# A change to a kernel

A Trainium2 kernel in raw Bass. Each change is traced through the code before it is run; then its result is given, and at the end why.

## The inputs

From the reference program:

~~~python
kernel_name = 'mk_seq_preln_d1_jaxref_r4_332231'
_drawn_inputs = setup_inputs
def setup_inputs(seed: int=0):
    np.random.seed(seed)
    _w = jnp.asarray
    def _L0_attn_setup():
        import jax, jax.numpy as jnp
        import numpy as np
        B, S, QD = (2, 1024, 512)
        H, D = (32, 64)
        INNER = H * D
        key = jax.random.key(seed)
        ks = jax.random.split(key, 6)
        scale = 1.0 / np.sqrt(QD)
        return {'hidden_states': jax.random.normal(ks[0], (B, S, QD), dtype=jnp.float32), 'Wq': jax.random.normal(ks[1], (QD, INNER), dtype=jnp.float32) * scale, 'Wk': jax.random.normal(ks[2], (QD, INNER), dtype=jnp.float32) * scale, 'Wv': jax.random.normal(ks[3], (QD, INNER), dtype=jnp.float32) * scale, 'Wo': jax.random.normal(ks[4], (INNER, QD), dtype=jnp.float32) * (1.0 / np.sqrt(INNER)), 'bo': jax.random.normal(ks[5], (QD,), dtype=jnp.float32) * 0.01}
    _L0_attn_in = _L0_attn_setup()
    def _L0_ffn_setup():
        import jax, jax.numpy as jnp
        import numpy as np
        E, TOP_K, D, H = (8, 2, 512, 352)
        B, S = (2, 512)
        key = jax.random.key(seed)
        ks = jax.random.split(key, 8)
        x = jax.random.normal(ks[0], (B, S, D), dtype=jnp.float32)
        gate_w = jax.random.normal(ks[1], (E, D), dtype=jnp.float32) * (1.0 / np.sqrt(D))
        gate_b = jax.random.normal(ks[2], (E,), dtype=jnp.float32) * 0.01
        bias = jnp.zeros((E,), dtype=jnp.float32)
        w1 = jax.random.normal(ks[3], (E, H, D), dtype=jnp.float32) * (1.0 / np.sqrt(D))
        b1 = jax.random.normal(ks[4], (E, H), dtype=jnp.float32) * 0.01
        w2 = jax.random.normal(ks[5], (E, D, H), dtype=jnp.float32) * (1.0 / np.sqrt(H))
        b2 = jax.random.normal(ks[6], (E, D), dtype=jnp.float32) * 0.01
        return {'x': x, 'gate_w': gate_w, 'gate_b': gate_b, 'bias': bias, 'w1': w1, 'b1': b1, 'w2': w2, 'b2': b2}
    _L0_ffn_in = _L0_ffn_setup()
    _d = {'L0_attn_hidden_states': _L0_attn_in['hidden_states'], 'L0_attn_Wq': _L0_attn_in['Wq'], 'L0_attn_Wk': _L0_attn_in['Wk'], 'L0_attn_Wv': _L0_attn_in['Wv'], 'L0_attn_Wo': _L0_attn_in['Wo'], 'L0_attn_bo': _L0_attn_in['bo'], 'L0_ffn_gate_w': _L0_ffn_in['gate_w'], 'L0_ffn_gate_b': _L0_ffn_in['gate_b'], 'L0_ffn_bias': _L0_ffn_in['bias'], 'L0_ffn_w1': _L0_ffn_in['w1'], 'L0_ffn_b1': _L0_ffn_in['b1'], 'L0_ffn_w2': _L0_ffn_in['w2'], 'L0_ffn_b2': _L0_ffn_in['b2']}
    _x0 = _d['L0_attn_hidden_states']
    _d['L0_attn_hidden_states'] = jax.random.normal(jax.random.fold_in(jax.random.key(seed), 1), (1, 2048, 512), dtype=_x0.dtype)
    del _x0
    return _d
def setup_inputs(seed=0):
    import zlib
    import numpy as np
    out = dict(_drawn_inputs(seed))
    spreads = {'L0_ffn_bias': (0.0, 0.1)}
    factors = {'L0_ffn_b1': 8.0, 'L0_ffn_b2': 8.0}
    for name, (base, spread) in spreads.items():
        noise = np.random.default_rng([zlib.crc32(name.encode()), seed]).standard_normal(out[name].shape)
        drawn = base * np.exp(spread * noise) if base else spread * noise
        out[name] = jnp.asarray(drawn.astype(out[name].dtype))
    for name, factor in factors.items():
        out[name] = (out[name] * factor).astype(out[name].dtype)
    return out
~~~

## The kernel

This version passes the check below. Parts that the changes do not touch are left out, as marked.

~~~python
from contextlib import ExitStack
import concourse.bass as bass
from concourse import mybir
F32 = mybir.dt.float32
F32R = mybir.dt.float32r
BF16 = mybir.dt.bfloat16
F16 = mybir.dt.float16
I32 = mybir.dt.int32
U16 = mybir.dt.uint16
U32 = mybir.dt.uint32
ALU = mybir.AluOpType
ACT = mybir.ActivationFunctionType
AX_X = mybir.AxisListType.X
ds = bass.ds
P = 128
T = 2048
D = 512
INNER = 2048
HD = 64
NT = T // P
FB = D // P
CW = 512
# ... lines 23 to 27 left out
H = 352
EH = E * H
HB = 3
HR = H - 2 * P
W1T = EH // P
NS = T * 2 // P + E - 1
TW = NS + 1
# ... lines 35 to 40 left out
KB = 1024
BASE = 16512
def block_kernel(nc, x, Wq, Wk, Wv, Wo, bo, gate_w, gate_b, gbias, w1, b1, w2, b2, out):
    xnT_dram = nc.dram_tensor("xnT_dram", (NT, P, D), F32, kind="Internal").ap()
    xr_dram = nc.dram_tensor("xr_dram", (ZEROED * P, 2 * D), U16, kind="Internal").ap()
    meta_dram = nc.dram_tensor("meta_dram", (MROWS * P, 2), F32, kind="Internal").ap()
    meta_rows = meta_dram.rearrange("(r p) v -> r (p v)", p=P)
    def sb(name, cols, at, dt=F32, parts=P):
        assert at + (2 if dt in (BF16, F16, U16) else 4) * cols <= 229344 - BASE, name
        return nc.alloc_sbuf_tensor_at(name, [parts, cols], dt, offset=BASE + at)
# ... lines 51 to 88 left out
    xp = sb("xp", 2 * D, 178 * KB, U16)
    xp_last = sb("xp_last", 2 * D, 180 * KB, U16)
# ... lines 91 to 93 left out
    M0 = 200 * KB
    ident = sb("ident", P, M0)
    ones = sb("ones", P, M0 + 512, F32R)
    neg_ident = sb("neg_ident", P, M0 + 512, F32R)
    bd_hi = sb("bd_hi", P, M0 + 1024, F32R)
    bd_lo = sb("bd_lo", P, M0 + 2048, F32R)
    bo_b = sb("bo_b", D, M0 + 3072)
    scores = sb("scores", E, M0 + 5120)
    top8 = sb("top8", E, M0 + 5152)
    topi8 = sb("topi8", E, M0 + 5184, U32)
    gb_b = sb("gb_b", E, M0 + 5760)
    gb2_b = sb("gb2_b", E, M0 + 5792)
    b1_in = sb("b1_in", H, 172 * KB, parts=E)
    gw_in = sb("gw_in", D, 174 * KB, parts=E)
    gwT = sb("gwT", FB * E, M0 + 5216)
    nrec = sb("nrec", 2 * HC, M0 + 5344)
    scores_pe = sb("scores_pe", E, M0 + 5408)
    xn2T = sb("xn2T", D, 201 * KB)
    b2_in = sb("b2_in", P, 174 * KB - 512, parts=FB * E)
    eps = sb("eps", 1, M0 + 5824)
    warm = sb("warm", 1, M0 + 5632)
    st6 = sb("st6", 6, M0 + 5856)
    mv = sb("mv", 2, M0 + 5888)
    rs = sb("rs", 5, M0 + 5920)
    nrm = sb("nrm", 3 * HC, M0 + 5952)
    top = sb("top", NT * E, M0 + 6048)
    topi = sb("topi", NT * E, M0 + 6560, U32)
    slot_token = sb("slot_token", TW, M0 + 7072, I32)
    slot_gate = sb("slot_gate", TW, M0 + 7232)
    tile_expert = sb("tile_expert", TW, M0 + 7392, I32)
    b1T = sb("b1T", HB * E, M0 + 7552)
    b2T = sb("b2T", FB * E, M0 + 7712)
    zero = sb("zero", D, 198 * KB)
    zero16 = sb("zero16", D, 198 * KB + 512, U16)
    w1_hi = sb("w1_hi", FB * EH, 0, F32R)
    w1_lo = sb("w1_lo", FB * EH, 44 * KB, F32R)
    w2_hi = sb("w2_hi", E * HB * D, 88 * KB, F32R)
    w2_lo = sb("w2_lo", E * HB * D, 136 * KB, F32R)
    w1_at = [(n * KB) for n in (152, 154, 156, 158, 190, 192, *range(104, 122, 2), 134, 136, 194, 182, 184, 186, 188)]
    w1_in = [sb(f"w1_in{k}", D, w1_at[k]) for k in range(W1T)]
    W2C = H + 1
    W2M = 156 * KB - 192
    w2_at = [122 * KB, 122 * KB + 5664, W2M + 5664, W2M, W2M + 2 * 5664, W2M + 3 * 5664,
# ... lines 137 to 143 stand in the diff
        at_ = used[0]
        used[0] += -(-(2 if dt is BF16 else 4) * cols // 32) * 32
        assert used[0] <= R2 + 4 * KB
        return sb(name, cols, at_, dt)
    iota_e = small_sb("iota_e", E)
    iota_j = small_sb("iota_j", TW)
    k128 = small_sb("k128", NT)
# ... lines 151 to 154 left out
    before = small_sb("before", P, BF16)
# ... lines 156 to 158 left out
    hot = [small_sb(f"hot{b}", 2 * E) for b in range(2)]
    idx2 = [small_sb(f"idx2{b}", 2) for b in range(2)]
    slot8 = [small_sb(f"slot8{b}", E) for b in range(2)]
    prod = small_sb("prod", 2 * E)
    slot_i = [small_sb(f"slot_i{b}", 2, I32) for b in range(2)]
    vals = [small_sb(f"vals{b}", 4) for b in range(2)]
    iota32 = sb("iota32", P, used[0], I32)
# ... lines 166 to 172 stand in the diff
    add_iota = sb("add_iota", TW, AT_END + 320, I32)
    n_e = small_sb("n_e", E)
    same2 = sb("same2", 2, AT_END + 480)
    add_after = sb("add_after", NS, M0 + 6656, I32)
    add_last = sb("add_last", 1, M0 + 6976, I32)
    far = sb("far", TW, M0 + 6816)
    gate_e = sb("gate_e", TW, M0 + 7840)
    h_in = sb("h_in", H, 186 * KB)
    hT_hi = [sb("hT_hi0", HB * P, 186 * KB + 1408, F32R), sb("hT_hi1", HB * P, M0 + 5120, F32R)]
    gx = sb("gx", D, 189 * KB)
    gT_hi = sb("gT_hi", D, 191 * KB, F32R)
# ... lines 184 to 189 stand in the diff
        def pb(name, n=1):
            return ctx.enter_context(nc.psum_tensor(name, [P, n * 512], F32))
        def sem(name):
            return ctx.enter_context(nc.semaphore(name))
        pA = pb("pA", 4)
        pK = pb("pK", 2)
        pT = pb("pT", 1)
        pX = pb("pX", 1)
# ... lines 198 to 291 left out
        w_lo_ready = sem("w_lo_ready")
# ... lines 293 to 296 left out
        s_meta = [sem(f"s_meta{i}") for i in range(2)]
        s_metain = sem("s_metain")
# ... lines 299 to 308 left out
        after_ready = sem("after_ready")
        meta_put = sem("meta_put")
        ids_ready = sem("ids_ready")
        far_ready = sem("far_ready")
# ... lines 313 to 316 left out
        rows_ready = sem("rows_ready")
        rec_lo = sem("rec_lo")
        rec_hi = sem("rec_hi")
# ... lines 320 to 323 left out
        h_ready = sem("h_ready")
        hT_put = sem("hT_put")
        hT_ready = sem("hT_ready")
        hT_hi_ready = sem("hT_hi_ready")
        hT_lo_ready = sem("hT_lo_ready")
# ... lines 329 to 331 left out
        WSTEPS = W1T + E * HB
        w_bank = lambda k: (pK, pK, pA, pA, pA, pA)[k % 6][:, (0, 1, 0, 1, 2, 3)[k % 6] * 512:((0, 1, 0, 1, 2, 3)[k % 6] + 1) * 512]
        PE_STEPS = [*range(4), 11, 15, 19, 22, 25, 31, 37]
        W1_SUBS = sum(k < W1T for k in PE_STEPS)
        DVE_STEPS = [k for k in range(WSTEPS) if k not in PE_STEPS]
# ... lines 337 to 348 left out
        block = ctx.enter_context(nc.Block(no_gpsimd_drain=True))
        f = lambda a: a.bitcast(F32)
        wide = lambda a, n: a.unsqueeze(2).to_broadcast([P, a.shape[1], n])
        many = lambda a, n: a.unsqueeze(1).to_broadcast([P, n, a.shape[1]])
        by8 = lambda a: a.rearrange("p (n e) -> p n e", e=E)
        tiles_of, up_to, spare, past = (small[:, i * E:(i + 1) * E] for i in range(4))
        blocks = lambda a: a[:, :].rearrange("p (f n) -> p f n", f=FB)
# ... lines 356 to 362 stand in the diff
        words = lambda a: a.bitcast(U16).rearrange("p (n h) -> p h n", h=2)
        @block.sync
        def _(sp):
            def load_wk(c):
                sp.dma_start(wk_in[:, :].rearrange("p (f n) -> p f n", f=FB),
                             Wk[:, c * CW:(c + 1) * CW].rearrange("(f p) n -> p f n", p=P)).then_inc(s_wk, 16)
            for g in range(4):
# ... lines 370 to 429 left out
            sp.dma_start(meta_rows[0:P, :], meta_src[:, :]).then_inc(meta_filled, 16)
            sp.dma_start(meta_rows[P:MROWS, :], meta_src[0:MROWS - P, :]).then_inc(meta_filled, 16)
            sp.wait_ge(zero_ready, 1)
            sp.dma_start(out[T:T + P, :], zero[:, :]).then_inc(dump_stored, 16)
            def load_w1(first, last, s_w1):
                for k in range(first, last):
# ... lines 436 to 463 left out
            def load_w2(e):
                sp.dma_start(w2_in[e][:, :].rearrange("p (f n) -> p f n", f=FB)[:, :, 0:H],
# ... lines 466 to 486 left out
            sp.wait_ge(w_sub_put, 4)
            load_w2(3)
            sp.wait_ge(xn2T_put, 2)
            sp.wait_ge(x2_stored, 16 * NT)
            sp.wait_ge(xp_ready, NT)
            load_w2(5)
            sp.wait_ge(w_put, W1T)
# ... lines 494 to 513 stand in the diff
            sp.wait_ge(x2_stored, 16 * NT)
            sp.wait_ge(dump_stored, 16)
        @block.gpsimd
        def _(pool):
            pool.memset(ident[:, :], 1.0).then_inc(pool_own, 1)
            pool.wait_ge(pool_own, 1)
            pool.affine_select(ident[:, :], ident[:, :], pattern=[[-1, P]], base=0, channel_multiplier=1,
# ... lines 521 to 555 left out
            link(pool.iota(iota32[:, 0:TW], pattern=[[1, TW]], base=0, channel_multiplier=0))
            link(pool.tensor_copy(iota_j[:, :], iota32[:, 0:TW]))
# ... lines 558 to 585 left out
            def put_mask(r, b, stored):
# ... lines 587 to 592 left out
                if stored is not None:
                    pool.wait_ge(s_meta[b], stored)
# ... lines 595 to 599 left out
            def put_rows(r, b):
# ... lines 601 to 603 left out
                for c in range(2):
                    pool.indirect_dma_start(xr_dram, bass.IndirectOffsetOnAxis(slot_i[b][:, c:c + 1].bitcast(U32), 0),
                                            rows[:, :], None).then_inc(s_xr_last if isinstance(r, int) and r == NT - 1 else s_xr, 16)
            def put_meta(b):
                for c in range(2):
                    pool.indirect_dma_start(meta_dram, bass.IndirectOffsetOnAxis(slot_i[b][:, c:c + 1].bitcast(U32), 0),
                                            vals[b][:, 2 * c:2 * c + 2], None).then_inc(s_meta[b], 16)
# ... lines 611 to 636 left out
            def add_out(i):
                if i >= 3:
                    other = pool.value_load(add_after[0:1, i - 1:i], min_val=16, max_val=16 * NS)
                if i == NS - 1:
                    last = pool.value_load(add_last[0:1, 0:1], min_val=16, max_val=16 * NS)
                    pool.wait_ge(s_add[i % 2], last)
                    pool.nop(nofuse=True)
                elif i >= 2:
# ... lines 645 to 648 left out
                elif i >= 1:
                    pool.wait_ge(s_add[1 - i % 2], 16)
                pool.wait_ge(y_ready, i + 1)
                rows = y_last[:, :] if i == NS - 1 else y[i % 2][:, :]
                pool.indirect_dma_start(out, bass.IndirectOffsetOnAxis(slot_token[:, i:i + 1].bitcast(U32), 0),
                                        rows, None, bounds_check=T - 1, oob_is_err=False,
                                        compute_op=ALU.add).then_inc(s_add[i % 2], 16)
            def put_b2(e):
                pool.tensor_copy(w2_in[e][:, :].rearrange("p (f n) -> p f n", f=FB)[:, :, H:H + 1],
# ... lines 658 to 688 left out
            pool.tensor_scalar(meta_row[:, :].unsqueeze(1), row8[:, :, 0:1], float(MROWS - 1), None, ALU.min).then_inc(rows_ready, 1)
# ... lines 690 to 692 left out
            pool.wait_ge(s_xr, 32 * (NT - 1))
            pool.wait_ge(s_xr_last, 32)
            put_b2(7)
            tab(pool.tensor_tensor(by8(cmp[:, :]), wide(iota_j[:, :], E), many(up_to, TW), ALU.subtract))
            tab(pool.tensor_scalar(by8(cmp[:, :]), by8(cmp[:, :]), 0.0, None, ALU.is_ge))
            fold(by8(cmp[:, :]), E)
            tab(pool.tensor_copy(padt[:, :].unsqueeze(2), by8(cmp[:, :])[:, :, 0:1]))
# ... lines 700 to 710 stand in the diff
            tab(pool.tensor_tensor(same[:, :], padt[:, 1:TW], padt[:, 0:NS], ALU.subtract))
            tab(pool.tensor_scalar(same[:, :], same[:, :], 0.0, None, ALU.is_equal))
            tab(pool.tensor_tensor(same2[:, 0:1], padt[:, NS - 1:NS], padt[:, NS - 3:NS - 2], ALU.subtract))
            tab(pool.tensor_scalar(padt[:, 0:NS], padt[:, 0:NS], E - 0.5, None, ALU.is_ge))
            tab(pool.tensor_tensor(same[:, 0:NS - 1], same[:, 0:NS - 1], padt[:, 1:NS], ALU.add))
            tab(pool.tensor_scalar(same[:, :], same[:, :], 1.0, -16.0, ALU.min, ALU.mult))
            tab(pool.tensor_scalar(same2[:, 1:2], same2[:, 0:1], 0.0, None, ALU.is_equal))
            tab(pool.tensor_tensor(same[:, :], same[:, :], add_base[:, :], ALU.add))
            tab(pool.tensor_tensor(same2[:, 0:1], same2[:, 1:2], padt[:, NS - 1:NS], ALU.add))
            tab(pool.tensor_scalar(same2[:, 1:2], same2[:, 0:1], 1.0, -16.0, ALU.min, ALU.mult))
# ... lines 721 to 726 stand in the diff
            pool.wait_ge(s_add[0], 16 * (NS // 2 + 1))
            pool.wait_ge(s_add[1], 16 * (NS // 2))
            pool.dma_reset()
        @block.scalar
        def _(act):
            def split_wk(c, b):
                if c == 0:
# ... lines 734 to 737 left out
                nc.scalar.copy(wk_hi[:, at_:at_ + CW], wk_in[:, b * CW:(b + 1) * CW]).then_inc(wk_hi_ready, 1)
# ... lines 739 to 741 left out
            def put_xnT(t):
                act.wait_ge(xnT_put, t + 1)
                nc.scalar.copy(xnT[:, ds(t * D, D)], pT[:, :]).then_inc(xnT_ready, 1)
            def split_xnT(n, t, b):
# ... lines 746 to 750 left out
                nc.scalar.copy(xnT_hi[:, b * D:(b + 1) * D], xnT[:, ds(t * D, D)]).then_inc(xnT_hi_ready, 1)
            def split_xn(n, t, b):
                if not (isinstance(n, int) and n < 2):
                    act.wait_ge(a_done, n - 1)
                nc.scalar.copy(xn_hi[:, b * D:(b + 1) * D], xn[:, ds(t * D, D)]).then_inc(xn_hi_ready, 1)
            def split_k(n, b):
# ... lines 757 to 759 left out
                nc.scalar.activation(k_hi[:, b * CW:(b + 1) * CW], pK[:, b * 512:(b + 1) * 512],
                                     ACT.Relu).then_inc(k_hi_ready, 1)
            def put_at(c):
                act.wait_ge(a_done, c * NT + NT)
                for b in range(2):
                    i = nc.scalar.copy(at[:, b * CW:(b + 1) * CW], pA[:, b * 512:(b + 1) * 512])
# ... lines 766 to 772 left out
            nc.scalar.copy(xnT_hi[:, 0:D], pT[:, :]).then_inc(xnT_hi_ready, 1)
# ... lines 774 to 785 left out
            nc.scalar.copy(b1T[:, 0:2 * E], pX[:, 32:32 + 2 * E])
            nc.scalar.copy(b1T[0:HR, 2 * E:3 * E], pX[0:HR, 32 + 2 * E:32 + 3 * E])
            nc.scalar.copy(gwT[:, :], pX[:, 96:128])
            nc.scalar.copy(b2T[:, :], pX[:, 64:96]).then_inc(bT_ready, 1)
# ... lines 790 to 804 left out
            def act_operands(n, b, loads):
                act.wait_ge(s_wv[b], loads)
                nc.scalar.copy(wv_hi[:, b * D:(b + 1) * D], wv_in[:, b * D:(b + 1) * D])
                nc.scalar.copy(wo_hi[:, b * D:(b + 1) * D], wo_in[:, b * D:(b + 1) * D]).then_inc(operands_hi, 1)
            def act_pair(n, j):
                nc.scalar.copy(blocks(at_hl)[:, :, 0:P], blocks(at)[:, :, j * P:(j + 1) * P])
                nc.scalar.copy(ks_hl[:, 0:P], kacc[:, ds(n * P, P)]).then_inc(c_hi_ready, 1)
            def act_part(n):
                act.wait_ge(kv_put, n + 1)
                nc.scalar.copy(part[:, :].rearrange("p (a n) -> p a n", a=2), halves(pT)[:, :, P:2 * P]).then_inc(part_ready, 1)
            def act_bd(n):
                act.wait_ge(kv_ready, n + 1)
                for h in range(2):
                    s = slice(h * HD, (h + 1) * HD)
                    i = nc.scalar.copy(bd_hi[s, s], kvT[s, s])
# ... lines 820 to 823 left out
            def act_m(n):
                act.wait_ge(m_put, n + 1)
                nc.scalar.copy(m_hi[:, ds(n * D, D)], m_bank(n)).then_inc(m_hi_ready, 1)
# ... lines 827 to 830 left out
            def act_steps(c, j, last):
                for i in range(4):
                    n = c * NT + 4 * j + i
                    split_k(n, i % 2)
                    split_xnT(n + 2, (i - 2 if last and i >= 2 else 4 * j + (i + 2)), i % 2)
                    if not (isinstance(n, int) and n == NC * NT - 1):
                        split_xn(n + 1, (0 if last and i == 3 else 4 * j + (i + 1)), 1 - i % 2)
                    if isinstance(c, int) and (j, i) in WQ_SPLIT:
# ... lines 839 to 842 left out
                        half_wq(*divmod(WQ_SPLIT.index((j, i)), 2))
# ... lines 844 to 851 left out
            def half_wq(c, h):
                act.wait_ge(s_wq[c], 16)
                s = slice(h * 2 * CW, (h + 1) * 2 * CW)
                nc.scalar.copy(wq_hi[c][:, s], wk_in[:, s]).then_inc(wq_hi_ready, 1)
# ... lines 856 to 866 left out
            def act_q(m, b):
# ... lines 868 to 870 left out
                nc.scalar.activation(q[:, b * CW:(b + 1) * CW], pK[:, b * 512:(b + 1) * 512], ACT.Relu).then_inc(q_ready, 1)
# ... lines 872 to 877 left out
            def act_qsT(m, b):
# ... lines 879 to 881 left out
                nc.scalar.copy(qsT_hi[:, b * CW:(b + 1) * CW], pA[:, (2 + b) * 512:(3 + b) * 512]).then_inc(qsT_hi_ready, 1)
            def act_qx(t, b):
                act.wait_ge(q_put, 7 if isinstance(t, int) and t == 2 else 4 * t - 4)
                act.wait_ge(s_xnTin, 16 * t - 16)
                nc.scalar.copy(xnT_hi[:, b * D:(b + 1) * D], xnT_in[:, :]).then_inc(xnT_hi_ready, 1)
# ... lines 887 to 941 left out
            def put_xn2T(t):
                act.wait_ge(xn2T_put, t + 1)
                act.wait_ge(meta_filled, 32)
                nc.scalar.copy(xn2T[:, :], pT[:, :]).then_inc(xn2T_ready, 1)
            def put_planes(t):
# ... lines 947 to 949 left out
                elif not (isinstance(t, int) and t == 0):
                    act.wait_ge(s_xr, 32 * t)
                to = xp_last if isinstance(t, int) and t == NT - 2 else xp
                nc.scalar.copy(planes(to), words(xn2[:, :])).then_inc(xp_ready, 1)
# ... lines 954 to 974 left out
            for n in range(2):
                i = nc.scalar.copy(gw_bank[n], gw_late[:, n * D:(n + 1) * D])
# ... lines 977 to 1004 left out
            def w_hi(k):
                act.wait_ge(w_put, k + 1)
                src, rows, dst = w_step(k, w1_hi, w2_hi, w_bank(k))
                nc.scalar.copy(dst, src).then_inc(w_hi_ready, 1)
            def w_act_lo(k):
                act.wait_ge(w_sub_put, PE_STEPS.index(k) + 1)
                src, rows, dst = w_step(k, w1_lo, w2_lo, w_bank(k))
                nc.scalar.copy(dst, src).then_inc(w_act_ready, 1)
            act.wait_ge(o_put, NC * NT)
            for k in range(3):
                w_hi(k)
            sqrt_var(2 * NT - 1)
            nc.scalar.activation(warm[:, :], eps[:, :], ACT.Silu)
            w_hi(3)
            w_act_lo(0)
            w_act_lo(1)
            w_hi(4)
            w_act_lo(2)
# ... lines 1023 to 1029 stand in the diff
            def act_rec(i, b):
                act.wait_ge(s_xt[b], 16 * (i // 2) + 16 if isinstance(i, int) else 8 * i + (16 - 8 * b))
                if isinstance(i, int) and i == 0:
                    act.wait_ge(w_put, W1T)
# ... lines 1034 to 1040 stand in the diff
                if not (isinstance(i, int) and i == 0):
                    act.wait_ge(h_put, i)
                nc.scalar.copy(gT_hi[:, :], gx[:, :]).then_inc(gT_hi_ready, 1)
            def act_h(i, b):
                act.wait_ge(h_put, i + 1)
                if isinstance(i, int) and i == 0:
# ... lines 1047 to 1053 stand in the diff
                if not (isinstance(i, int) and i == 0):
                    act.wait_ge(hT_lo_ready, i)
                for n in range(HB):
                    w = min(P, H - n * P)
                    last = nc.scalar.activation(hT[0:w, n * P:(n + 1) * P], pX[0:w, n * P:(n + 1) * P], ACT.Silu,
                                                bias=b1T[0:w, ds(n * E + e, 1)])
                last.then_inc(hT_ready, 1)
            def act_expert(i, b):
                if not isinstance(i, int) or i + 1 < NS:
                    act_gT(i + 1)
                act_h(i, b)
                if not isinstance(i, int) or i + 2 < NS:
# ... lines 1066 to 1082 stand in the diff
            for i in range(NS - 3, NS):
                act_expert(i, i % 2)
        @block.vector
        def _(dve):
            def newton_rstd(n):
                dve.wait_ge(sqrt_ready, n + 1)
                nc.vector.reciprocal(rs[:, 1:2], rs[:, 0:1]).then_inc(rstd_step, 1)
# ... lines 1090 to 1123 left out
            def split_k(n, b):
                dve.wait_ge(k_hi_ready, n + 1)
                s = slice(b * CW, (b + 1) * CW)
                nc.vector.scalar_tensor_tensor(out=k_lo[:, s], in0=pK[:, b * 512:(b + 1) * 512], scalar=0.0,
                                               in1=f(k_hi[:, s]), op0=ALU.max, op1=ALU.subtract
                                               ).then_inc(k_lo_ready, 1)
            def add_k(c, n, b):
# ... lines 1131 to 1135 left out
                nc.vector.scalar_tensor_tensor(out=acc, in0=pK[:, b * 512:(b + 1) * 512], scalar=0.0, in1=acc,
                                               op0=ALU.max, op1=ALU.add).then_inc(kacc_done, 1)
            def put_at(c):
                dve.wait_ge(a_done, c * NT + NT)
                for b in range(2, 4):
                    i = nc.vector.tensor_copy(at[:, b * CW:(b + 1) * CW], pA[:, b * 512:(b + 1) * 512])
# ... lines 1142 to 1204 left out
            def dve_chunk(c):
                for j in range(4):
                    for i in range(4):
# ... lines 1208 to 1213 left out
                        if isinstance(c, int) and (j, i) in WQ_SPLIT:
                            half_wq(*divmod(WQ_SPLIT.index((j, i)), 2))
# ... lines 1216 to 1239 left out
            def dve_qsT(m, b):
                dve.wait_ge(qsT_hi_ready, m + 1)
                s = slice(b * CW, (b + 1) * CW)
                lo(qsT_lo[:, s], pA[:, (2 + b) * 512:(3 + b) * 512], qsT_hi[:, s]).then_inc(qsT_lo_ready, 1)
# ... lines 1244 to 1247 left out
            def residual(t):
# ... lines 1249 to 1252 left out
                o = pA[:, 512:1024] if isinstance(t, int) and t == 1 else pX[:, :]
# ... lines 1254 to 1260 left out
            def dots(t, first, last):
                dve.wait_ge(xn2_ready, t + 1)
                for e in range(first, last):
# ... lines 1264 to 1266 left out
                    elif isinstance(t, int) and t == 1 and e == 0:
# ... lines 1268 to 1331 left out
            nc.vector.tensor_scalar(neg_ident[:, :], ident[:, :], -1.0, None, ALU.mult).then_inc(neg_ready, 1)
# ... lines 1333 to 1404 left out
            nc.vector.tensor_copy(planes(xp), words(xn2[:, :])).then_inc(xp_ready, 1)
            def w_lo(k):
                dve.wait_ge(w_hi_ready, k + 1)
                if k == 32:
                    dve.wait_ge(w_sub_put, PE_STEPS.index(31) + 1)
                if k == WSTEPS - HB - 1:
                    dve.wait_ge(w_put, WSTEPS)
                src, rows, dst = w_step(k, w1_lo, w2_lo, w_bank(k))
                hi = w_step(k, w1_hi, w2_hi, w_bank(k))[2]
                nc.vector.tensor_tensor(dst, src, f(hi), ALU.subtract).then_inc(w_lo_ready, 1)
            v = nc.vector
            lo_steps = lambda a, b: [w_lo(k) for k in range(a, b) if k in DVE_STEPS]
# ... lines 1417 to 1424 left out
                dve.wait_ge(tiles_step, 3)
                v.tensor_tensor(c8, by8(tri8[:, :]), many(tiles_of, E), ALU.mult).then_inc(tiles_step, 1)
                dve.wait_ge(tiles_step, 4)
                v.tensor_reduce(up_to, c8, AX_X, ALU.add).then_inc(up_to_ready, 1)
            put_slot8(NT - 2, 0)
            lo_steps(0, 6)
            put_scores(NT - 1)
# ... lines 1432 to 1438 stand in the diff
                v.memset(hT[96:97, 2 * P:3 * P], 1.0).then_inc(hT_ones, 1)
            def put_gates():
                dve.wait_ge(tanh_ready, 1)
                v.tensor_scalar(slot_gate[:, :], gate_e[:, :], -0.5, 0.5, ALU.mult, ALU.add).then_inc(gates_ready, 1)
            def dve_rec(i, b):
                dve.wait_ge(s_xt[b], 16 * (i // 2) + 16 if isinstance(i, int) else 8 * i + (16 - 8 * b))
                if isinstance(i, int) and i == 0:
                    dve.wait_ge(w_put, W1T)
# ... lines 1447 to 1453 stand in the diff
            def dve_hT(i, b):
                dve.wait_ge(hT_ready, i + 1)
                if not (isinstance(i, int) and i < 2):
                    dve.wait_ge(y_put, i - 1)
                v.tensor_copy(hT_hi[b][:, :], hT).then_inc(hT_hi_ready, 1)
                dve.wait_ge(hT_hi_ready, i + 1)
                lo(hT_lo[b][:, :], hT, hT_hi[b][:, :]).then_inc(hT_lo_ready, 1)
            def dve_y(i, b, added):
                dve.wait_ge(y_put, i + 1)
                if not (isinstance(i, int) and i < 2):
# ... lines 1464 to 1483 stand in the diff
                dve_gT(i + 1)
                dve_rec(i + 2, i - 2)
                dve_y(i - 2, i - 2, 0)
                dve_hT(i, i - 2)
            with dve.Fori(2, (NS - 3) // 2) as h:
                for b in range(2):
                    dve_gT(2 * h + (b + 1))
                    dve_rec(2 * h + (b + 2), b)
                    dve_y(2 * h + (b - 2), b, 16 * h - 16)
                    dve_hT(2 * h + b, b)
            for i in range(NS - 3, NS):
                if i + 1 < NS:
                    dve_gT(i + 1)
                if i + 2 < NS:
                    dve_rec(i + 2, i % 2)
                dve_y(i - 2, i % 2, 16 * ((i - 2) // 2))
                dve_hT(i, i % 2)
            dve_y(NS - 2, 1, 16 * ((NS - 2) // 2))
            dve.wait_ge(y_put, NS)
            v.tensor_scalar(y_last[:, :], y_bank[0], slot_gate[:, NS - 1:NS], None, ALU.mult).then_inc(y_ready, 1)
        @block.tensor
        def _(pe):
            def three(dst, lhs, rhs, start, stop):
                nc.tensor.matmul(dst, lhs[0], rhs[0], start=start, stop=False)
                nc.tensor.matmul(dst, lhs[0], rhs[1], start=False, stop=False)
                return nc.tensor.matmul(dst, lhs[1], rhs[0], start=False, stop=stop)
            def two(pair, at, n):
                return (pair[0][:, at:at + n] if isinstance(at, int) else pair[0][:, ds(at, n)],
                        pair[1][:, at:at + n] if isinstance(at, int) else pair[1][:, ds(at, n)])
            pe.wait_ge(ident_ready, 1)
            def transpose_xn(t, b):
# ... lines 1515 to 1517 left out
                for i in range(FB):
                    last = nc.tensor.transpose(pT[:, i * P:(i + 1) * P], xn[:, t * D + i * P:t * D + (i + 1) * P], ident[:, :])
                last.then_inc(xnT_put, 1)
            def project_k(n, c, b):
# ... lines 1522 to 1524 left out
                for i in range(FB):
                    if isinstance(n, int) and n == 0:
                        pe.wait_ge(wk_lo_ready, i + 1)
                    last = three(pK[:, b * 512:(b + 1) * 512], two((xnT_hi, xnT_lo), b * D + i * P, P),
                                 two((wk_hi, wk_lo), c * (FB * CW) + i * CW, CW), i == 0, i == FB - 1)
                last.then_inc(kproj_done, 1)
            def accumulate_at(n, b, start=False, stop=False):
                pe.wait_ge(xn_lo_ready, n + 1)
                pe.wait_ge(k_lo_ready, n + 1)
                for i in range(FB):
                    last = three(pA[:, i * 512:(i + 1) * 512], two((xn_hi, xn_lo), b * D + i * P, P),
                                 two((k_hi, k_lo), b * CW, CW), start, stop)
                last.then_inc(a_done, 1)
            def keep_clock(n):
                for _ in range(n):
                    nc.tensor.transpose(pA[:, 0:P], ident[:, :], ident[:, :])
# ... lines 1541 to 1545 left out
            for b in range(FB):
                nc.tensor.transpose(pX[:, 96 + b * E:96 + (b + 1) * E], gw_in[:, b * P:(b + 1) * P], ident[0:E, 0:E])
            for b in range(HB):
                w = min(P, H - b * P)
                nc.tensor.transpose(pX[0:w, 32 + b * E:32 + (b + 1) * E], b1_in[:, b * P:b * P + w], ident[0:E, 0:E])
            nc.tensor.transpose(pX[:, 64:96], b2_in[:, :], ident[0:32, 0:32]).then_inc(bT_put, 1)
# ... lines 1552 to 1578 left out
            def pe_m(n, b):
# ... lines 1580 to 1583 left out
                three(m_bank(n), (bd_hi[:, :], bd_lo[:, :]), two((wo_hi, wo_lo), b * D, D), True, True).then_inc(m_put, 1)
# ... lines 1585 to 1604 left out
            def project_q(m, t, c, b):
# ... lines 1606 to 1614 left out
                for i in range(FB):
                    last = three(pK[:, bank * 512:(bank + 1) * 512], two((xnT_hi, xnT_lo), b * D + i * P, P),
                                 two((wq_hi[c], wq_lo[c]), i * CW, CW), i == 0, i == FB - 1)
                last.then_inc(q_put, 1)
            def transpose_qs(m, b):
# ... lines 1620 to 1622 left out
                for j in range(CB):
                    i = nc.tensor.transpose(pA[:, (2 + b) * 512 + j * P:(2 + b) * 512 + (j + 1) * P],
                                            qs[:, b * CW + j * P:b * CW + (j + 1) * P], ident[:, :])
                i.then_inc(qsT_put, 1)
            def times_m(m, c, b, o):
# ... lines 1628 to 1630 left out
                for j in range(CB):
                    last = three(o, two((qsT_hi, qsT_lo), b * CW + j * P, P),
                                 two((m_hi, m_lo), (c * CB + j) * D, D), c == 0 and j == 0, c == NC - 1 and j == CB - 1)
                last.then_inc(o_put, 1)
# ... lines 1635 to 1637 left out
            def first_times(m):
                t, c = FIRST[m]
                times_m(m, c, m % 2, pA[:, 512:1024] if t else pX[:, :])
# ... lines 1641 to 1644 left out
            def transpose_xn2(t):
                pe.wait_ge(xn2_ready, t + 1)
                for i in range(FB):
                    last = nc.tensor.transpose(pT[:, i * P:(i + 1) * P], xn2[:, i * P:(i + 1) * P], ident[:, :])
                last.then_inc(xn2T_put, 1)
            def score(n):
                pe.wait_ge(xn2T_ready, n + 1)
                for i in range(FB):
                    last = nc.tensor.matmul(pT[:, 0:E], xn2T[:, i * P:(i + 1) * P], gwT[:, i * E:(i + 1) * E],
                                            start=i == 0, stop=i == FB - 1)
                last.then_inc(score_put, 1)
# ... lines 1656 to 1694 left out
            times_m(8, 0, 0, pX[:, :])
# ... lines 1696 to 1698 left out
            times_m(9, 1, 1, pX[:, :])
# ... lines 1700 to 1712 left out
            def pe_tile(t, b):
                for c in range(NC):
# ... lines 1715 to 1721 left out
                    times_m(m - 2, (c - 2) % 4, c % 2, pX[:, :])
            for c in range(NC):
# ... lines 1724 to 1731 left out
                times_m(10 + c, (c - 2) % 4, c % 2, pX[:, :])
# ... lines 1733 to 1735 left out
            def raw(k, whole):
                bank = w_bank(k)
                for b in range(FB):
# ... lines 1739 to 1744 left out
                    i = nc.tensor.matmul(bank[0:w, b * P:(b + 1) * P], src, ident[:, :],
                                         is_transpose=True, start=b == 0, stop=whole and b == FB - 1)
                return i
            def w_transpose(k):
# ... lines 1749 to 1757 left out
                if k - 6 in PE_STEPS:
                    pe.wait_ge(w_act_ready, PE_STEPS.index(k - 6) + 1)
                elif k - 6 in DVE_STEPS:
                    pe.wait_ge(w_lo_ready, DVE_STEPS.index(k - 6) + 1)
# ... lines 1762 to 1766 left out
            def subtract_hi(k):
                pe.wait_ge(w_hi_ready, k + 1)
                raw(k, False)
                dst, rows, hi = w_step(k, w1_hi, w2_hi, w_bank(k))
# ... lines 1771 to 1774 left out
            times_m(4 * NT - 2, 2, 0, pX[:, :])
            times_m(4 * NT - 1, 3, 1, pX[:, :])
# ... lines 1777 to 1790 left out
            score(1)
            for k in range(8, 16):
                w_transpose(k)
                if k - 2 in PE_STEPS:
                    subtract_hi(k - 2)
                if k == 14:
                    rank(NT - 1, 1)
# ... lines 1798 to 1805 stand in the diff
                    subtract_hi(k - 2)
# ... lines 1807 to 1824 stand in the diff
                    last = nc.tensor.transpose(pX[0:w, n * P:(n + 1) * P], h_in[:, n * P:n * P + w], ident[:, :])
                last.then_inc(hT_put, 1)
            def pe_y(i, b, e):
                pe.wait_ge(hT_lo_ready, i + 1)
                if isinstance(i, int) and i < 2:
                    pe.wait_ge(w_lo_ready, len(DVE_STEPS))
                    pe.wait_ge(w_act_ready, len(PE_STEPS))
                else:
                    pe.wait_ge(y_ready, i - 1)
                for n in range(HB):
                    w = min(P, W2C - n * P)
                    hs = (hT_hi[b][0:w, n * P:(n + 1) * P], hT_lo[b][0:w, n * P:(n + 1) * P])
                    at_ = e * (HB * D) + n * D
                    last = three(y_bank[b], hs, (w2_hi[0:w, ds(at_, D)], w2_lo[0:w, ds(at_, D)]),
                                 n == 0, n == HB - 1)
                last.then_inc(y_put, 1)
            def expert(i):
                return pe.value_load(tile_expert[0:1, ds(i, 1)], min_val=0, max_val=E - 1)
# ... lines 1843 to 1868 stand in the diff
    import numpy as np
    import concourse.bacc as bacc
    from concourse.bass_utils import run_bass_kernel_spmd as _run
    nc = bacc.Bacc("TRN2", target_bir_lowering=False, num_devices=1)
    arrays, args = {}, []
    for name in _NAMES:
        a = np.ascontiguousarray(inputs["L0_" + name])
# ... lines 1876 to 1883 left out
~~~

## The check

Each version is built for the chip and then run in the instruction-level simulator with its race detector on. The run must end, and the outputs must be finite and agree with the reference within bounds. A version can fail by a data race, a semaphore race, a deadlock, NaN or inf, wrong values, a read of memory that it has not written, or a refusal by the build. The simulator fills memory that was never written with NaN and refuses most reads of bytes that still belong to an earlier tile. The race detector takes semaphore waits and drains, with what follows from them, as order. Queue order serves between TensorE's matmuls and transposes, except in the row-tile case below; on another engine it does not order a compute instruction's write after an earlier compute instruction's read, whatever the distance. It also counts as data races, when nothing orders them, two engines on one PSUM bank and 32-partition quadrant, reads included; two matmuls from different row tiles of one tiling mode into one bank and quadrant; and two Pool instructions in which different Q7 cores both read or both write the same 16 partitions, the cores being counted from each operand's start partition. A wait on an engine's compute instruction covers its earlier compute instructions. Most reads of SBUF or PSUM bytes last written under another tensor's name are refused, padding included.

## Change 1, to the kernel above

~~~diff
--- before.py
+++ after.py
@@ -137,7 +137,7 @@
              W2M + 5 * 5664, W2M + 4 * 5664]
     w2_in = [sb(f"w2_in{e}", FB * W2C, w2_at[e]) for e in range(E)]
     meta_src = sb("meta_src", 2 * P, M0 + 1024)
-    meta_in = sb("meta_in", 2 * P, M0 + 3072)
+    meta_in = sb("meta_in", 2 * P, 199 * KB)
     R2 = 196 * KB
     used = [R2]
     def small_sb(name, cols, dt=F32):
@@ -166,7 +166,7 @@
     cmp = small_sb("cmp", TW * E)
     small = small_sb("small", 6 * E)
     meta_row = sb("meta_row", 1, M0 + 8000, I32)
-    AT_END = M0 + 4096
+    AT_END = 195 * KB + 384
     padt = sb("padt", TW, AT_END)
     add_base = sb("add_base", NS, AT_END + 160)
     same = sb("same", NS, AT_END + 320)
@@ -184,6 +184,7 @@
     gT_lo = sb("gT_lo", D, 193 * KB, F32R)
     hT_lo = [sb("hT_lo0", HB * P, 195 * KB, F32R), sb("hT_lo1", HB * P, 195 * KB + 1536, F32R)]
     xgT = [sb("xgT0", 2 * D, M0 + 1024, U16), sb("xgT1", 2 * D, 184 * KB, U16)]
+    second = sb("second", 2 * D, M0 + 3072, U16)
     y = [sb("y0", D, 198 * KB), sb("y1", D, M0 + 3072)]
     y_last = sb("y_last", D, 189 * KB)
     with ExitStack() as ctx:
@@ -356,7 +357,9 @@
         gw_bank = (pA[:, 0:512], pA[:, 512:1024], gw_late[:, 2 * D:3 * D])
         m_bank = lambda n: pA[:, 0:512] if isinstance(n, int) and n >= NP - 4 else pX[:, :]
         halves = lambda a: a[:, :].rearrange("p (a n) -> p a n", a=2)
-        h_bank = (pK[:, 0:H], pA[:, 0:H])
+        h_bank = lambda i, b: pA[:, 1024:1024 + H] if isinstance(i, int) and i == 0 else (pK[:, 0:H], pA[:, 0:H])[b]
+        planes_of = lambda i, b: second if isinstance(i, int) and i == 1 else xgT[b]
+        meta_bank = pA[:, 1536:1536 + 2 * TW]
         y_bank = (pK[:, 512:1024], pA[:, 512:1024])
         hT = pT[:, 0:HB * P]
         planes = lambda a: a[:, :].rearrange("p (h n) -> p h n", h=2)
@@ -494,20 +497,21 @@
             sp.wait_ge(w_sub_put, W1_SUBS)
             load_w2(6)
             def load_tile(i):
-                if i == 0:
-                    sp.wait_ge(rows_ready, 1)
-                elif i == 1:
+                if i == 3:
                     sp.wait_ge(w_put, WSTEPS - HB)
-                else:
+                if i >= 2:
                     sp.wait_ge(rec_lo, i - 1)
                     sp.wait_ge(rec_hi, i - 1)
                 row = sp.value_load(meta_row[i:i + 1, 0:1], min_val=0, max_val=MROWS - 1)
-                sp.dma_start_transpose(xgT[i % 2][:, :].rearrange("p (c n) -> p c n", n=P),
+                sp.dma_start_transpose(planes_of(i, i % 2)[:, :].rearrange("p (c n) -> p c n", n=P),
                                        xr_dram[ds(row * P, P), :]).then_inc(s_xt[i % 2], 16)
             sp.wait_ge(s_xr, 32 * (NT - 1))
             sp.wait_ge(s_xr_last, 32)
+            sp.wait_ge(rows_ready, 1)
+            for i in range(2):
+                load_tile(i)
             load_w2(7)
-            for i in range(NS):
+            for i in range(2, NS):
                 load_tile(i)
             sp.wait_ge(s_add[0], 16 * (NS // 2 + 1))
             sp.wait_ge(s_add[1], 16 * (NS // 2))
@@ -700,11 +704,6 @@
             pool.tensor_scalar(tile_expert[:, :], padt[:, :], float(E - 1), None, ALU.min).then_inc(experts_ready, 1)
             for b in range(2):
                 put_meta(b)
-            pool.wait_ge(rows_ready, 1)
-            for b in range(2):
-                pool.wait_ge(s_meta[b], 16 * NT)
-            pool.indirect_dma_start(meta_in[:, :], None, meta_rows, bass.IndirectOffsetOnAxis(meta_row[:, :].bitcast(U32), 0)
-                                    ).then_inc(s_metain, 16)
             pool.wait_ge(experts_ready, 1)
             tab(pool.iota(add_iota[:, :], pattern=[[16, TW // 2], [0, 2]], base=16, channel_multiplier=0))
             tab(pool.tensor_copy(add_base[:, :], add_iota[:, 0:NS]))
@@ -721,6 +720,11 @@
             tab(pool.tensor_scalar(add_last[:, :], same2[:, 1:2], float(16 * (NS // 2)), None, ALU.add))
             pool.tensor_copy(add_after[:, :], same[:, :]).then_inc(after_ready, 1)
             pool.wait_ge(after_ready, 1)
+            pool.wait_ge(rows_ready, 1)
+            for b in range(2):
+                pool.wait_ge(s_meta[b], 16 * NT)
+            pool.indirect_dma_start(meta_in[:, :], None, meta_rows, bass.IndirectOffsetOnAxis(meta_row[:, :].bitcast(U32), 0)
+                                    ).then_inc(s_metain, 16)
             pool.wait_ge(ids_ready, 1)
             for i in range(NS):
                 add_out(i)
@@ -1023,7 +1027,7 @@
             put_xn2T(1)
             w_hi(5)
             w_act_lo(3)
-            for k in range(6, 41):
+            for k in range(6, 40):
                 w_hi(k)
                 if k - 2 in PE_STEPS:
                     w_act_lo(k - 2)
@@ -1034,7 +1038,7 @@
                     act.wait_ge(w_sub_put, W1_SUBS)
                 else:
                     act.wait_ge(gT_lo_ready, i)
-                nc.scalar.copy(words(gx[:, :])[:, 0, :], planes(xgT[b])[:, 0, :]).then_inc(rec_lo, 1)
+                nc.scalar.copy(words(gx[:, :])[:, 0, :], planes(planes_of(i, b))[:, 0, :]).then_inc(rec_lo, 1)
             def act_gT(i):
                 act.wait_ge(rec_hi, i + 1)
                 act.wait_ge(rec_lo, i + 1)
@@ -1047,7 +1051,7 @@
                     act.wait_ge(w_put, WSTEPS - HB)
                 else:
                     act.wait_ge(hT_put, i)
-                nc.scalar.copy(h_in[:, :], h_bank[b]).then_inc(h_ready, 1)
+                nc.scalar.copy(h_in[:, :], h_bank(i, b)).then_inc(h_ready, 1)
             def act_silu(i):
                 e = act.value_load(tile_expert[0:1, ds(i, 1)], min_val=0, max_val=E - 1)
                 act.wait_ge(hT_put, i + 1)
@@ -1066,17 +1070,17 @@
                     act_rec(i + 2, b)
                 act_silu(i)
             act_rec(0, 0)
-            w_hi(41)
+            w_hi(40)
             act_gT(0)
-            for k in range(42, WSTEPS):
+            for k in range(41, WSTEPS):
                 w_hi(k)
             act_rec(1, 1)
             act.wait_ge(experts_ready, 1)
             act.wait_ge(hT_ones, 2)
             act_expert(0, 0)
+            act_expert(1, 1)
             act.wait_ge(far_ready, 1)
             nc.scalar.activation(gate_e[:, :], far[:, :], ACT.Tanh, scale=0.5).then_inc(tanh_ready, 1)
-            act_expert(1, 1)
             with act.Fori(1, (NS - 3) // 2) as h:
                 for b in range(2):
                     act_expert(2 * h + b, b)
@@ -1432,7 +1436,7 @@
             lo_steps(6, 11)
             put_slot8(NT - 1, 1)
             tiles_per_expert()
-            lo_steps(11, 41)
+            lo_steps(11, 40)
             def hT_fill():
                 v.memset(hT[96:128, 2 * P:3 * P], 0.0).then_inc(hT_ones, 1)
                 dve.wait_ge(hT_ones, 1)
@@ -1447,7 +1451,7 @@
                     dve.wait_ge(w_sub_put, W1_SUBS)
                 else:
                     dve.wait_ge(gT_lo_ready, i)
-                v.tensor_copy(words(gx[:, :])[:, 1, :], planes(xgT[b])[:, 1, :]).then_inc(rec_hi, 1)
+                v.tensor_copy(words(gx[:, :])[:, 1, :], planes(planes_of(i, b))[:, 1, :]).then_inc(rec_hi, 1)
             def dve_gT(i):
                 dve.wait_ge(gT_hi_ready, i + 1)
                 lo(gT_lo[:, :], gx[:, :], gT_hi[:, :]).then_inc(gT_lo_ready, 1)
@@ -1464,20 +1468,24 @@
                     dve.wait_ge(s_add[b], added)
                 v.tensor_scalar(y[b][:, :], y_bank[b], slot_gate[:, ds(i, 1)], None, ALU.mult).then_inc(y_ready, 1)
             dve_rec(0, 0)
-            w_lo(41)
+            w_lo(40)
             dve_gT(0)
-            for k in range(42, WSTEPS):
+            for k in range(41, WSTEPS):
                 w_lo(k)
             dve_rec(1, 1)
             hT_fill()
+            dve_gT(1)
+            dve_rec(2, 0)
+            dve.wait_ge(after_ready, 1)
+            dve_hT(0, 0)
+            dve_gT(2)
+            dve_rec(3, 1)
+            for b in range(2):
+                dve.wait_ge(s_meta[b], 16 * NT)
+            dve_hT(1, 1)
             dve.wait_ge(meta_put, 1)
-            v.tensor_copy(slot_token[:, :], pX[:, 0:TW]).then_inc(ids_ready, 1)
-            v.tensor_copy(far[:, :], pX[:, TW:2 * TW]).then_inc(far_ready, 1)
-            dve.wait_ge(after_ready, 1)
-            for i in range(2):
-                dve_gT(i + 1)
-                dve_rec(i + 2, i)
-                dve_hT(i, i)
+            v.tensor_copy(slot_token[:, :], meta_bank[:, 0:TW]).then_inc(ids_ready, 1)
+            v.tensor_copy(far[:, :], meta_bank[:, TW:2 * TW]).then_inc(far_ready, 1)
             put_gates()
             dve.wait_ge(gates_ready, 1)
             for i in range(2, 4):
@@ -1798,8 +1806,8 @@
             def meta_transpose():
                 pe.wait_ge(s_metain, 16)
                 m = meta_in[0:TW, :].rearrange("p (r v) -> p r v", v=2)
-                nc.tensor.transpose(pX[:, 0:TW], m[:, :, 0], ident[0:TW, 0:TW])
-                nc.tensor.transpose(pX[:, TW:2 * TW], m[:, :, 1], ident[0:TW, 0:TW]).then_inc(meta_put, 1)
+                nc.tensor.transpose(meta_bank[:, 0:TW], m[:, :, 0], ident[0:TW, 0:TW])
+                nc.tensor.transpose(meta_bank[:, TW:2 * TW], m[:, :, 1], ident[0:TW, 0:TW]).then_inc(meta_put, 1)
             for k in range(16, WSTEPS - 2):
                 w_transpose(k)
                 if k - 2 in PE_STEPS:
@@ -1807,18 +1815,18 @@
             def pe_h(i, b, e):
                 pe.wait_ge(gT_lo_ready, i + 1)
                 if isinstance(i, int) and i < 2:
-                    pe.wait_ge(w_lo_ready, DVE_STEPS.index(44 if i else 42) + 1)
+                    pe.wait_ge(w_lo_ready, DVE_STEPS.index(44 if i else 40) + 1)
                 else:
+                    if isinstance(i, int) and i == 2:
+                        pe.wait_ge(w_lo_ready, len(DVE_STEPS))
                     pe.wait_ge(h_ready, i - 1)
                 for n in range(FB):
-                    last = three(h_bank[b], two((gT_hi, gT_lo), n * P, P), two((w1_hi, w1_lo), e * H + n * EH, H),
+                    last = three(h_bank(i, b), two((gT_hi, gT_lo), n * P, P), two((w1_hi, w1_lo), e * H + n * EH, H),
                                  n == 0, n == FB - 1)
                 last.then_inc(h_put, 1)
             def pe_hT(i):
                 pe.wait_ge(h_ready, i + 1)
-                if isinstance(i, int) and i == 0:
-                    pe.wait_ge(far_ready, 1)
-                else:
+                if not (isinstance(i, int) and i == 0):
                     pe.wait_ge(hT_ready, i)
                 for n in range(HB):
                     w = min(P, H - n * P)
@@ -1843,26 +1851,29 @@
             for k in range(WSTEPS - 2, WSTEPS):
                 w_transpose(k)
             pe.wait_ge(experts_ready, 1)
-            pe_h(0, 0, expert(0))
+            first, next_ = expert(0), expert(1)
+            pe_h(0, 0, first)
+            pe_hT(0)
+            pe_h(1, 1, next_)
+            third = expert(2)
+            pe_hT(1)
             meta_transpose()
-            pe_hT(0)
-            pe_h(1, 1, expert(1))
-            pe_hT(1)
+            pe_h(2, 0, third)
+            def y_then_h(i, b):
+                this, following = expert(i - 2), expert(i + 1)
+                pe_y(i - 2, b, this)
+                pe_hT(i)
+                pe_h(i + 1, 1 - b, following)
             for i in range(2, 4):
-                pe_h(i, i % 2, expert(i))
-                pe_y(i - 2, i % 2, expert(i - 2))
-                pe_hT(i)
+                y_then_h(i, i % 2)
             with pe.Fori(2, NS // 2) as h:
                 for b in range(2):
-                    i = 2 * h + b
-                    pe_h(i, b, expert(i))
-                    pe_y(2 * h + (b - 2), b, expert(2 * h + (b - 2)))
-                    pe_hT(i)
-            pe_h(NS - 1, 0, expert(NS - 1))
+                    y_then_h(2 * h + b, b)
             pe_y(NS - 3, 0, expert(NS - 3))
+            last = expert(NS - 2), expert(NS - 1)
             pe_hT(NS - 1)
-            pe_y(NS - 2, 1, expert(NS - 2))
-            pe_y(NS - 1, 0, expert(NS - 1))
+            pe_y(NS - 2, 1, last[0])
+            pe_y(NS - 1, 0, last[1])
 _NAMES = ["attn_hidden_states", "attn_Wq", "attn_Wk", "attn_Wv", "attn_Wo", "attn_bo",
           "ffn_gate_w", "ffn_gate_b", "ffn_bias", "ffn_w1", "ffn_b1", "ffn_w2", "ffn_b2"]
 def kernel(**inputs):
~~~

### Trace

1. Hunks in order.
   - `meta_in` goes to 199 KB.
   - `AT_END` (`padt`, `add_base`, `same`, `add_iota`, `same2`) goes to 195 KB+384.
   - New `second` takes M0+3072..5120.
   - `h_bank` puts tile 0 in pA bank 2, `planes_of` puts tile 1 in `second`, and `meta_bank` is pA bank 3.
   - SP loads tiles 0 and 1 before `load_w2(7)`; the `w_put` 43 wait moves to tile 3.
   - The Pool gather of `meta_in` moves behind `after_ready`.
   - ACT and DVE do `act_rec(0)`/`dve_rec(0)` before step 40 instead of 41, and tanh follows expert 1.
   - DVE's first two tiles are reordered, with new `s_meta` waits.
   - PE takes the metadata transposes after `pe_hT(1)`, drops the `far_ready` wait, and issues `pe_h(i+1)` after `pe_hT(i)`.

2. Constants: NS = 32+7 = 39, TW = 40, W1T = 22, WSTEPS = 46, W1_SUBS = 7. `w_bank` gives 40→pA2, 41→pA3, 42→pK0, 43→pK1, 44→pA0, 45→pA1.

3. Does `padt` at 195 KB+384 hit a live buffer? `w1_in[17]` sits at 194..196 KB and PE reads it in `w_transpose(17)`. Pool writes `padt` after `put_b2(7)`. That call writes column 352 of each block of `w2_in[7]` (base 182208 B). Block 2's column is at 186440 B, inside `w1_in[18]` (186368..188416). The race-free version must therefore already order it after `w_transpose(18)`, though the wait itself is left out. PE order puts step 17 before that, and 17 is not in `PE_STEPS`, so nothing rereads it. The write is covered.

4. The other side of that region is `hT_lo[0]`, 195..196.5 KB. It is first written by `dve_hT(0, 0)`, behind `dve.wait_ge(after_ready, 1)`. `after_ready` is raised after the last read of `same`, and `add_last`'s read of `same2` is earlier in Pool's chained `tab` operations. `hT_lo[1]`, 196.5..198 KB, lies over small buffers, `vals` and `slot_i` perhaps among them, which feed the metadata scatters. Each parity issues 8 tiles × 2 × 16 = 256 = `16 * NT`, and DVE waits that full count before `dve_hT(1, 1)`. Before `hot` come at least 32+160+64+256 = 512 bytes, so the scatter sources start beyond `hT_lo[0]`'s end. Closed.

5. Does `meta_in` at 199 KB overwrite something still read? `zero` covers 198..200 KB and its store to `out` raises `dump_stored`. The printed small buffers before `cmp` total at least 32+160+64+256+128+64+64+64+64+64 = 960 B, then `cmp` 1280 B and `small` 192 B. Thus `small` begins at or past 198 KB+192, inside `zero`. Its `up_to` is written by DVE before `up_to_ready`, so the passing version must already order the dump store before that write, and Pool's later gather inherits it. `zero16` fills `xr_dram`, whose scatters Pool has already waited for. If `cmp` or `small` reaches 199 KB, its Pool reads end before `after_ready`, which precedes the gather.

6. `y[0]` overlays `meta_in`. DVE waits `meta_put` before `dve_y(0, 0, 0)`, and `meta_put` is on the second transpose. PE reads partitions 0..39 under the same name, after `s_metain` 16. Closed.

7. `second` lies over `bo_b` and the later `y[1]`. SP writes it after all scatters (`s_xr` 480, `s_xr_last` 32), which depend on every tile's residual. `padt` and `meta_in` have left that range. Readers `act_rec(1, 1)` and `dve_rec(1, 1)` wait `s_xt[1]` ≥ 16; both precede the gT work for tile 1, far before `dve_y(1)`. Only integer 1 selects `second`; in the loops `planes_of` gives `xgT[b]`.

8. Tile 3 is the first in `xgT1`, 184..186 KB, inside `w2_in[6]` (187872..193520 B). That buffer is read in steps 40..42. `w_put` ≥ 43 covers them, and the last PE subtraction is step 37. Tile 2 waits `rec_lo`, `rec_hi` ≥ 1, and tile 3 waits 2. `rows_ready` precedes both new `value_load`s. All transposes stay on the SP stream, so the Trainium skill's warning on two transposing streams is not met.

9. Can doing tile 0 before step 40 hang? ACT has finished `w_hi(39)` and `w_act_lo(37)`; DVE has finished up to 39. PE can reach `w_transpose(45)`, which needs step 39. SP's tile 0 needs rows and scatters, not step 40. `w_lo(42)` wants `w_put` 46; that needs `w2_in[7]`, and `load_w2(7)` follows only two loads without rec waits. No cycle shows in the printed lines.

10. PSUM starts. `pe_h(0)` uses pA2, last held by step 40; it waits `DVE_STEPS.index(40) + 1`, and `w_lo(40)` had waited for `w_hi(40)`. `pe_h(1)` uses pA0 and waits step 44. `pe_h(2)` uses pK0, step 42, and waits for all DVE steps. `meta_bank` is pA3, step 41, after the step 44 wait. ACT-made low parts up to 37 were waited for by `w_transpose(43)`. The y banks wait for everything in `pe_y`.

11. Is `pX` safe without `far_ready`? The transposes now go to `meta_bank`, so `pX` holds nothing of them. Older DVE readers precede `gT_lo_ready` 1 and ACT readers precede `h_ready` 1, both waited for by PE before `pe_hT(0)`.

12. First trips. PE h(0) raises `h_put` 1; ACT gT(1), h(0), rec(2), silu(0); DVE gT(1), rec(2), hT(0). PE h(1) needs `gT_lo_ready` 2, and `h_put` 2 releases ACT gT(2) and DVE gT(2). DVE hT(0) does not depend on metadata, and ACT silu(1) needs `hT_lo_ready` 1, already due. PE's `pe_hT(1)` precedes the `s_metain` wait. Pool's gather needs only scatters and tables. `meta_put` then frees DVE copies, `far_ready`, tanh and gates. PE h(2) waits `gT_lo_ready` 3, raised before DVE's `meta_put` wait. No circle.

13. Trip i = 2: PE y(0), hT(2) with `h_ready` 3 and `hT_ready` 2, then h(3) with `gT_lo_ready` 4. DVE raises 4 in `dve_gT(3)` after ACT's gT(3), which needs `h_put` 3 from h(2). DVE y(0) meets `y_put` 1. A middle trip i = 20 has the same form: h(21) waits `h_ready` 20, so bank 1 has been drained of tile 19. Last trip i = 37: y(35), hT(37), h(38) into pK0 with `expert(38)`; the tail does y(36), hT(38), y(37), y(38). All tiles occur once.

14. `hT_hi[1]` (M0+5120..6656) ends where `add_after` starts, and its older `top` data are read by Pool before `after_ready`. `far` and `slot_token` are written after `after_ready`; `ids_ready` still precedes `add_out`.

15. No fault is met. The riskiest new access is the gather into `meta_in` over `zero` and the small buffers, closed by the `up_to_ready` chain and `after_ready`. Next is `padt` over `w1_in[17]`, closed by the order `put_b2(7)` already requires. The residual risk is in names whose placement is left out. The forecast is a pass.

Verdict before the run: it passes the check (chance of passing: 86 in 100).

### Result

The version passed the check.

## Why change 1 passed

A near version failed with a data race:

~~~text
RaceCondition: Single-core race (core 0)
WRITE(hT_lo1_212) without proper synchronization with prior op READ(slot_i0_187) that updates s_meta0 to 240, but this WRITE only waited on s_meta0 >= 224.
Prior Instruction I-1674 :  PL DMACopy out=[dt.float32@meta_dram_set:[[2, 17536], [1, 2]]] in=[dt.float32@vals0_189_set:[[4, 128], [1, 2]], dt.uint32@slot_i0_187_set:[[2, 128], [1, 1]], R[Pool_last_index_1672]] queue=qPoolDynamic mode=Copy oob_is_err=True cce_op=AluOpType.bypass single_packet=False ant_dge_precooked=False  update:S[s_meta0]+=16
[cut]
~~~

From that version to this one:

~~~diff
--- before.py
+++ after.py
@@ -1481,4 +1481,6 @@
             dve_gT(2)
             dve_rec(3, 1)
+            for b in range(2):
+                dve.wait_ge(s_meta[b], 16 * NT)
             dve_hT(1, 1)
             dve.wait_ge(meta_put, 1)
~~~

The easiest place to break is `dve_hT(1, 1)`, now issued before `dve.wait_ge(meta_put, 1)`. It writes `hT_lo1`, 195 KB+1536 to 198 KB, over `slot_i0` by the message above, an index of the metadata scatters; their source `vals` follows it closely in the allocation, but left-out lines hide its exact place. The old order covered this: DVE waited `meta_put`, behind `s_metain`, and Pool had waited `s_meta[b]` at `16 * NT` before that gather.

`after_ready` is no substitute. It is raised by a Pool compute instruction, while the last `put_meta(b)` DMAs may still be reading their operands. The new DVE waits restore the edge. Each semaphore gets 8 tiles × 2 scatters × 16 = 256, exactly `16 * NT`, so no scatter remains.

The near version lacks only those two waits. Its message pairs the `hT_lo1` write with I-1674's read of `slot_i0`, which raises `s_meta0` to 240, while DVE knew only 224 = 7 × 32: the first of the last pair was uncovered. The rule behind the message: the write must be ordered after the DMA's read, here by its semaphore. The Trainium skill's DMA page agrees that only the full count shows a transfer finished.

On a chip. No chip run of this version is shown, and a pass in the simulator leaves that open.

The trace in hindsight. The forecast was right. Step 4 decided it: it took `slot_i` and `vals` as possibly under `hT_lo[1]`, counted 256, and closed on the waits before `dve_hT(1, 1)`. Its "perhaps among them" is confirmed by the message for `slot_i0`; the message shows no overlap for `vals`. Step 15 named the `meta_in` gather as riskiest, while the near failure was at step 4's place. Steps 3 and 5 inferred left-out waits from overlaps in the passing kernel, step 11 took older `pX` readers unseen, and step 9 spoke only for printed lines; the pass settles those doubts for the check.

To carry over. When a write is moved ahead of a wait, list every buffer it overlays and every DMA that reads them. A compute semaphore of the issuing engine does not stand in for the DMA's own full count, unless that engine had waited for the DMA first.
